# A change to a kernel

A Trainium2 kernel in raw Bass. Each change is traced through the code before it is run; then its result is given, and at the end why.

## The inputs

From the reference program:

~~~python
kernel_name = 'mk_gnn_preln_d1_gnn_r16_510f3c'
~~~

The reference program's inputs, by name, type and shape:

~~~text
x: float32 [6250, 128]
src: int32 [206250]
dst: int32 [206250]
L0_gnn_Wl0: float32 [256, 128]
L0_gnn_bl0: float32 [256]
L0_gnn_Wr0: float32 [256, 128]
L0_gnn_gamma0: float32 [256]
L0_gnn_beta0: float32 [256]
L0_gnn_Wl1: float32 [256, 256]
L0_gnn_bl1: float32 [256]
L0_gnn_Wr1: float32 [256, 256]
L0_gnn_gamma1: float32 [256]
L0_gnn_beta1: float32 [256]
L0_gnn_Wl2: float32 [128, 256]
L0_gnn_bl2: float32 [128]
L0_gnn_Wr2: float32 [128, 256]
~~~

## The kernel

This version passes the check below. Parts that the changes do not touch are left out, as marked.

~~~python
from contextlib import ExitStack
import concourse.bass as bass
from concourse import mybir
from concourse.alu_op_type import AluOpType as ALU
F32 = mybir.dt.float32
F16 = mybir.dt.float16
I32 = mybir.dt.int32
U32 = mybir.dt.uint32
ACT = mybir.ActivationFunctionType
AX = mybir.AxisListType
P = 128
GD = 2
BD = 250
GPB = BD // GD
HE = 64
GPS = 10
NST = -(-GPB // GPS)
NCELL = 3
EPS = 1e-5
S0 = 1024.0
GPH = 20
NHOT = 4
NBT = 4
NTAB = 8
NG1 = 4
NG2 = 2
WIN = 31
WT = (9, 9, 9, 10)
WE = 1280
RPG = 9
NGOT = 2
NEAR = 3
class Tally:
    def __init__(self):
        self.n = 0
    def up(self):
        self.n += 1
        return self.n
def gnn_program(nc, n_edges, x, pairs, dst_rows, samples, const_f, iota_h, WlT, WrT, vecs, out):
    N, F0 = x.shape
    E = n_edges
    EP = pairs.shape[0] * pairs.shape[1]
    R = dst_rows.shape[0]
    NA = -(-N // P)
    LAST = N - P * (NA - 1)
    NB = N // BD
    NT = -(-E // P)
    FULL = NA - 1
    assert N % BD == 0 and GPS * NA <= 512 and NT * P <= EP and NB >= NG1 + 4
    flat_pairs = pairs.rearrange("r c two -> (r c) two")
    pe, dve, act, pool, sp = nc.tensor, nc.vector, nc.scalar, nc.gpsimd, nc.sync
    batches = [(0, 1)]
    while batches[-1][1] < NB:
        batches.append((batches[-1][1], min(NB, batches[-1][1] + NBT)))
    batch_of = {c: q for q, (c0, c1) in enumerate(batches) for c in range(c0, c1)}
    def slot_uses(q, k):
        return sum(c1 - c0 > k for c0, c1 in batches[:q + 1])
    chores = {}
    for k, c in enumerate(range(*batches[1])):
        chores[5 + k] = ("shift", 1, c)
        chores[12 + k] = ("turn", 1, c)
# ... lines 62 to 78 stand in the diff
    quarter_from = {a0: k for k, (a0, _) in enumerate(quarters)}
    SPH = GPH // GPS
    NHB = -(-NST // SPH)
    groups = [(a0, min(4, FULL - a0), P) for a0 in range(0, FULL, 4)] + [(FULL, 1, LAST)]
    NG = len(groups)
    group_of = {a: g for g, (a0, n, _) in enumerate(groups) for a in range(a0, a0 + n)}
    vec_groups = [g for g in range(NG - 1) if g % 3 == 2]
    act_groups = [g for g in range(NG) if g not in vec_groups]
    ln_at = {(4 + g) if 4 + g < NST else NST + (4 + g - NST): g for g in range(NG)}
    xcuts = [FULL * k // 4 for k in range(4)] + [NA]
    x_parts = [[(a0, a1, r) for a0, a1, r in ((xcuts[k], min(xcuts[k + 1], FULL), P), (FULL, xcuts[k + 1], LAST))
                if a0 < a1] for k in range(4)]
    def step_groups(i):
        return min(GPS, GPB - GPS * i)
    def hot_of(t):
        return NHB * (t // NST) + t % NST // SPH
    def last_step(h):
        return NST * (h // NHB) + min(NST, SPH * (h % NHB) + SPH) - 1
    loose = list(range(NB - 2 - NG1, NB - 2))
    gathered = [[], loose, loose[0:NG2]]
    W = 8 * len(loose)
    wins = [[2 * loose.index(b) + h for b in gathered[layer] for h in range(2)] for layer in range(3)]
    gbase = [0, 0, len(wins[1])]
    rounds = [[(n, k, t) for n, k in enumerate(wins[layer]) for t in range(RPG)] for layer in range(3)]
    rbase = [0, 0, len(rounds[1])]
    rowf = [0, 512, 256]
    def tiles_of(t):
        return [(t, j) for j in range(4)] + ([(t + 1, 3)] if t == RPG - 1 else [])
    landed = {}
    n = [0] * NGOT
    for layer in (1, 2):
        for r, (_, _, t) in enumerate(rounds[layer]):
            n[r % NGOT] += 16 * len(tiles_of(t))
            landed[layer, r] = n[r % NGOT]
    orders = [list(range(NB))] + [[c for c in o if c not in gathered[layer]]
                                  for layer, o in ((1, list(range(NB))[::-1]), (2, list(range(NB))))]
    visits = [(layer, c) for layer in range(3) for c in orders[layer]]
    vbase = [0, NB, NB + len(orders[1])]
    visit_of = [{c: vbase[layer] + j for j, c in enumerate(orders[layer])} for layer in range(3)]
    slot_of = [{c: c % 2 for c in orders[0]}]
    for layer in (1, 2):
        first = slot_of[-1][orders[layer][0]]
        slot_of.append({c: (first + j) % 2 for j, c in enumerate(orders[layer])})
        assert all(slot_of[layer][c] == slot_of[layer - 1][c] for c in orders[layer][0:2])
    ring_in = {}
    for s in range(2):
        n = 0
        for layer in (1, 2):
            for j, c in enumerate(orders[layer]):
                if slot_of[layer][c] == s:
                    n += j >= 2
                    ring_in[layer, c] = 16 * n
    sweeps = [[], [], []]
    for layer in (1, 2):
        D = len(orders[layer])
        alone = D % 2 or 2 * (layer == 1)
        sweeps[layer] = [[j, j + 1] for j in range(0, D - alone, 2)] + [[j] for j in range(D - alone, D)]
    sweep_of = [{j: u for u, js in enumerate(k) for j in js} for k in sweeps]
    sbase = [0, 0, len(sweeps[1])]
    def swept(layer, u):
        return NB + sbase[layer] + u + 1
    def places(layer, u):
        js = sweeps[layer][u]
        t0 = NA * (js[0] - 2)
        if len(js) == 2:
            return [(t0 + 2 * a + part, a, (part,)) for a in range(NA) for part in range(2)]
        return [(t0 + a, a, (0, 1)) for a in range(NA)]
    dense_lin = [{}, {}, {}]
    for layer, a0 in ((1, NA // 4), (2, NA // 4)):
        o = orders[layer]
        for u, js in enumerate(sweeps[layer][1:]):
            for k, j in enumerate(sweeps[layer][u]):
                dense_lin[layer][NA * (js[0] - 2) + a0 + k * (NA if len(js) == 2 else NA // 4)] = [o[j]]
    dense_lin[1][NA * (len(orders[1]) - 3) + NA - 8] = [orders[1][-1]]
    dense_lin[2][NA * (len(orders[2]) - 3) + NA - 8] = [orders[2][-1]]
    begin = [0, NA - NA // 4, 2 * NA]
    ends_at = [0, NA * (len(orders[1]) - 2) - 12, NA * (len(orders[2]) - 2) - 40]
    take, fold, turn_at, lin_at, hot_at = ([{} for _ in range(3)] for _ in range(5))
    for layer in (1, 2):
        nh = len(rounds[layer]) + 2
# ... lines 159 to 183 left out
    firsts_steps = [t for t, (what, _, _) in chores.items() if what == "firsts"]
# ... lines 185 to 195 left out
    with ExitStack() as ctx:
# ... lines 197 to 233 left out
        firsts = sb("firsts", [P, NB])
# ... lines 235 to 334 left out
        tables = [None] + [nc.dram_tensor(f"table{k}", [N, rowf[k]], F16).ap() for k in (1, 2)]
# ... lines 336 to 360 left out
        def sync_layer0():
# ... lines 362 to 375 left out
            for c in range(NB + 1):
                if c >= 1:
                    rcb_load(c - 1)
                for t in range(NST * c, NST * (c + 1)):
                    what, q, _ = chores.get(t, ("", 0, 0))
# ... lines 381 to 445 left out
        def pool_layer0():
# ... lines 447 to 460 left out
            for t in range(NST * NB):
                what, q, _ = chores.get(t, ("", 0, 0))
                if what == "rows":
                    pool_rows(q)
                elif what == "windows":
                    pool_windows(q)
                elif what == "ends":
                    pool_ends(q)
                elif what == "place" and q > 1:
# ... lines 470 to 547 left out
        def act_layer0():
# ... lines 549 to 553 left out
            for c in range(NB + 1):
                for i in range(NST):
# ... lines 556 to 573 left out
                    what, q, b = chores.get(t, ("", 0, 0))
# ... lines 575 to 578 left out
                    elif what == "turn":
# ... lines 580 to 646 left out
        def dve_windows(q, own):
# ... lines 648 to 653 left out
            dve.scalar_tensor_tensor(firsts[:, c0:c1], row_i[:, c0:c1], 256.0, off[:, c0:c1],
# ... lines 655 to 753 left out
        def dve_hot(c, i):
# ... lines 755 to 762 left out
            for v, o, w in ((1, hot_src(h), P), (0, hot_pos(h), NA)):
                place = tab[:, c % NTAB, v, g0:g0 + 2 * q].rearrange("p (q t) -> p q t", t=2)
                ins = dve.tensor_tensor(o[:, 0:q, :, :], iota2[:, 0:w, :].unsqueeze(1).to_broadcast((P, q, w, 2)),
                                        place.unsqueeze(2).to_broadcast((P, q, w, 2)), ALU.is_equal)
# ... lines 767 to 838 left out
            dve.tensor_scalar(inverse.bitcast(F32), low.bitcast(F32), 2.0 ** -14, None, ALU.mult).then_inc(v_sums, 1)
        def dve_stats(layer, b):
            if layer == 0:
                dve.wait_ge(a_z, 2 * (b + 1))
            else:
                dve.wait_ge(v_z1, lins[1].index(b) + 1)
            for m in range(2):
                dve.bn_stats(st[:, m, b, :], Z[:, m, BD * b:BD * b + BD]).then_inc(v_stats, 1)
        def dve_last_stats():
            b = NB - 1
            for m in range(2):
                dve.wait_ge(a_z, 2 * NB - 1 + m)
                dve.bn_stats(st[:, m, b, :], Z[:, m, BD * b:BD * b + BD]).then_inc(v_stats, 1)
                dve.wait_ge(v_stats, 2 * NB - 1 + m)
                dve.bn_aggr(mv[:, m, :], st[:, m, 0:NB, :]).then_inc(v_aggr, 1)
        def dve_bases(own):
            dve.wait_ge(d_const, 16)
            dve.tensor_scalar(base_i[:, 0:1], thr[:, 0:1], 1.0 / GD, None, ALU.mult).then_inc(v_own, 1)
            dve.wait_ge(v_own, own.up())
            dve.tensor_scalar(base_i[:, 1:2], base_i[:, 0:1], 2, None, ALU.logical_shift_right).then_inc(v_own, 1)
            dve.wait_ge(v_own, own.up())
            dve.scalar_tensor_tensor(base[:, 0:1], base_i[:, 1:2], -4.0, base_i[:, 0:1], ALU.mult, ALU.add).then_inc(v_own, 1)
            dve.wait_ge(v_own, own.up())
            dve.tensor_scalar(base[:, 1:2], base[:, 0:1], float(WIN), float(BD * loose[0]),
                              ALU.mult, ALU.add).then_inc(v_own, 1)
            own.up()
            dve.tensor_scalar(base[:, 5:6], base[:, 0:1], 2.5, WIN - 0.5, ALU.is_ge, ALU.add).then_inc(v_own, 1)
            own.up()
            dve.tensor_scalar(base[:, 6:7], base[:, 0:1], 2.5, -60000.0, ALU.is_ge, ALU.mult).then_inc(v_own, 1)
            dve.wait_ge(v_own, own.up())
            dve.scalar_tensor_tensor(base[:, 2:3], base_i[:, 1:2], BD / 2.0, base[:, 1:2], ALU.mult, ALU.add).then_inc(v_own, 1)
            dve.wait_ge(v_own, own.up())
            dve.tensor_scalar(base[:, 3:4], base[:, 2:3], -1.0, None, ALU.mult).then_inc(v_own, 1)
            own.up()
            dve.tensor_scalar(base[:, 4:5], base[:, 2:3], -0.5, None, ALU.add).then_inc(v_own, 1)
            dve.wait_ge(v_own, own.up())
            dve.tensor_scalar(base[:, 6:7], base[:, 6:7], 30000.0, None, ALU.add).then_inc(v_own, 1)
            own.up()
            dve.memset(gt[:, :], 0.0).then_inc(v_base, 1)
        def dve_group_tables():
            for i, (b, out) in enumerate(((7, src_i), (2, loc))):
                dve.wait_ge(t_gtab, i + 1)
                dve.tensor_copy(out[:, :].rearrange("p (k t j) -> p t k j", t=10, j=4),
                                bank[b][:, 0:10 * W].rearrange("p (t k j) -> p t k j", t=10, j=4)).then_inc(v_src, 1)
        def dve_group_hot(layer, n):
            k = wins[layer][n]
            dve.wait_ge(v_src, 2)
            if gbase[layer] + n >= 2:
                dve.wait_ge(t_round, RPG * (gbase[layer] + n - 1))
            at = loc[:, 40 * k:40 * k + 40].rearrange("p (q t) -> p q t", t=2)
            dve.tensor_tensor(ghot(layer, n), iota2[:, 0:32, :].unsqueeze(1).to_broadcast((P, 20, 32, 2)),
                              at.unsqueeze(2).to_broadcast((P, 20, 32, 2)), ALU.is_equal).then_inc(v_ghot, 1)
        def dve_group_mean(layer, n, own):
            k = wins[layer][n]
            F = rowf[layer] // 2
            b = bank[sum_bank[layer]]
            mean = gsum[:, 0:F]
            dve.wait_ge(d_rcg, 64)
            dve.wait_ge(t_round, RPG * (gbase[layer] + n + 1))
            if gbase[layer] + n:
                dve.wait_ge(t_gturn, gbase[layer] + n)
            dve.tensor_scalar(mean, b[:, 0:F], rcg[:, k:k + 1], None, ALU.mult).then_inc(v_own, 1)
            dve.wait_ge(v_own, own.up())
            dve.scalar_tensor_tensor(mean, b[:, F:2 * F], rcg[:, k:k + 1], mean, ALU.mult, ALU.add).then_inc(v_gsum, 1)
        dve_own = Tally()
        def dve_layer0():
            own = dve_own
            dve_bases(own)
            dve_rows(0, own)
            dve_lnstats(0, own)
            dve_windows(0, own)
            dve_rows(1, own)
            dve_ends(0)
            dve_lnstats(1, own)
            dve_shift(0, 0)
            dve_tile(0)
            dve_place(0)
            dve_table(0, own)
            for c in range(NB + 1):
                for i in range(NST):
# ... lines 919 to 925 stand in the diff
                    elif t == 2:
                        dve_windows(1, own)
                        dve_lnstats(3, own)
                        dve_lnscales(own, 1)
                    elif t == 4:
                        dve_count(0, own)
                    elif t == 6:
                        dve.wait_ge(d_w, 16 * 7)
                        dve.tensor_scalar(wr[0][:, :, :], wr[0][:, :, :], 1.0 / S0, None, ALU.mult).then_inc(v_wr0, 1)
                    if t in ln_at and ln_at[t] in vec_groups:
                        dve_norm(ln_at[t])
                    what, q, b = chores.get(t, ("", 0, 0))
                    if what == "rows":
                        dve_rows(q, own)
                    elif what == "windows":
                        dve_windows(q, own)
                    elif what == "ends":
                        dve_ends(q)
                    elif what == "shift":
                        dve_shift(q, b)
                    elif what == "tile":
                        dve_tile(q)
                    elif what == "place" and q <= 1:
                        dve_place(q)
                    elif what == "table":
                        dve_table(q, own)
                    elif what == "count":
                        dve_count(q, own)
                    b = made0.get((c, i - (8 if c < NB else 4)))
                    if b is not None:
                        dve_stats(0, b)
                    if c == NB and i == 2:
                        heads = [c0 for c0, _ in batches]
                        dve.wait_ge(v_count, len(batches))
                        dve.tensor_copy(tot[:, NB:NB + 1], tot[:, 0:1]).then_inc(v_own, 1)
                        dve.wait_ge(v_own, own.up())
                        for c0 in heads[1:-1]:
                            dve.tensor_tensor(tot[:, NB:NB + 1], tot[:, NB:NB + 1], tot[:, c0:c0 + 1],
                                              ALU.add).then_inc(v_own, 1)
                            dve.wait_ge(v_own, own.up())
                        dve.tensor_tensor(tot[:, NB:NB + 1], tot[:, NB:NB + 1], tot[:, heads[-1]:heads[-1] + 1],
                                          ALU.add).then_inc(v_own, 1)
                        own.up()
                        parts_at = [batches[q][0] + 1 for q in range(len(batches)) if loose_part(q)]
                        dve.tensor_scalar(tot[:, NB + 1:NB + 2], tot[:, parts_at[0]:parts_at[0] + 1], -1.0, None,
                                          ALU.mult).then_inc(v_own, 1)
                        dve.wait_ge(v_own, own.up())
                        for k in parts_at[1:-1]:
                            dve.tensor_tensor(tot[:, NB + 1:NB + 2], tot[:, NB + 1:NB + 2], tot[:, k:k + 1],
                                              ALU.subtract).then_inc(v_own, 1)
                            dve.wait_ge(v_own, own.up())
                        dve.tensor_tensor(tot[:, NB + 1:NB + 2], tot[:, NB + 1:NB + 2],
                                          tot[:, parts_at[-1]:parts_at[-1] + 1], ALU.subtract).then_inc(v_tot, 1)
                    if (c, i) == (NB - 5, 4):
                        dve_norms(0, own)
                    elif (c, i) == (NB - 5, 10):
                        dve_absolute(1, own)
                    elif (c, i) == (NB - 4, 3):
                        dve_norms(1, own)
                    elif (c, i) == (NB - 4, 8):
                        dve_absolute(2, own)
                    elif (c, i) == (NB - 3, 9):
                        dve_spread(1, own)
                    elif (c, i) == (NB - 2, 9):
                        dve_spread(2, own)
                    elif (c, i) == (NB - 1, 9):
                        dve.wait_ge(t_isp, 1)
                        for m in range(2):
                            dve.tensor_copy(isp1[:, m:m + 1], bank[MISC0][:, 256 + P * m:256 + P * m + 1]).then_inc(v_isp, 1)
                    elif (c, i) == (NB, 4):
                        dve.wait_ge(t_isp, 2)
                        dve.tensor_copy(isp[:, :], bank[MISC0][:, P:P + 1]).then_inc(v_isp, 1)
            dve_mean(NB - 1, [AGG0], 1.0 / S0, NB)
            dve.wait_ge(t_tot, 1)
            dve.tensor_scalar(cut[:, 0:1], bank[5][:, 0:1], float(E), None, ALU.is_equal).then_inc(v_own, 1)
            dve.wait_ge(v_own, own.up())
            dve.scalar_tensor_tensor(flag[:, :], bank[5][:, 1:2], 0.0, cut[:, 0:1], ALU.is_equal, ALU.mult).then_inc(v_flag, 1)
            dve_last_stats()
        def pe_bank_read(t):
            pe.wait_ge(a_tab, turned_before(t))
# ... lines 1006 to 1019 left out
        def pe_ends(q, t):
# ... lines 1021 to 1024 left out
            pe.matmul(bank[MISC0][0:P - 1, 2 * P:2 * P + c1 - c0], ident[:, 1:P], firsts[:, c0:c1],
# ... lines 1026 to 1103 left out
        def pe_layer0():
# ... lines 1105 to 1107 left out
            for c in range(NB + 1):
                work = [(a, part) for a in range(NA) for part in range(2)]
                done = 0
                for i in range(NST):
# ... lines 1112 to 1124 left out
                    what, q, b = chores.get(t, ("", 0, 0))
                    if what == "turn":
                        pe_turn(q, b)
                    elif what == "firsts":
# ... lines 1129 to 1170 left out
        def general():
# ... lines 1172 to 1178 left out
            table = [nc.dram_tensor(f"rows{k}", [N, w], F32).ap() for k, w in enumerate((P, 2 * P, 2 * P))]
            rows = parts[:, :].bitcast(F32).rearrange("p (a f) -> p a f", a=NA)
# ... lines 1181 to 1196 left out
            def sync_general():
# ... lines 1198 to 1206 left out
                for layer in range(3):
# ... lines 1208 to 1211 left out
                    for a0, a1, r in ((0, FULL, P), (FULL, NA, LAST)):
                        src = X[0:r, a0:a1, :] if layer == 0 else rows[0:r, a0:a1, :]
                        sp.dma_start(table[layer][a0 * P:a0 * P + (a1 - a0) * r, :]
                                     .rearrange("(a p) f -> p a f", p=r), src).then_inc(g_tab, 16)
                sp.wait_ge(g_tab, 16 * 6)
                for a0, a1, r in ((0, FULL, P), (FULL, NA, LAST)):
                    sp.dma_start(rows[0:r, a0:a1, 0:P], x[a0 * P:a0 * P + (a1 - a0) * r, :]
# ... lines 1219 to 1223 left out
            def pool_general():
                quiet(pool)
                for layer in range(3):
                    pool.wait_ge(g_tab, 32 * (layer + 1))
                    for c in range(NB):
                        with pool.Fori(0, NT) as i:
# ... lines 1230 to 1233 left out
                            pool.indirect_dma_start(
                                out=gen_g[:, 0:P * nk[layer]], out_offset=None, in_=table[layer],
# ... lines 1236 to 1241 left out
            def dve_general():
# ... lines 1243 to 1293 left out
                for a in range(NA):
# ... lines 1295 to 1304 left out
                    dve.scalar_tensor_tensor(dd[0:r, a % 4, 0, :], dd[0:r, a % 4, 0, :], sm[0:r, 2, a:a + 1],
                                             rows[0:r, a, 0:P], ALU.subtract, ALU.add).then_inc(g_fin, 1)
            def act_general():
# ... lines 1308 to 1310 left out
                for layer in range(3):
# ... lines 1312 to 1324 left out
                    for a in range(NA):
# ... lines 1326 to 1329 left out
                        else:
                            act.copy(rows[0:r, a, :], bank[0][0:r, 0:256]).then_inc(g_row, 1)
# ... lines 1332 to 1671 left out
        ends = {}
        u = 0
        for j in range(2, D2):
            ends[j] = []
            for p in fin_places[j]:
# ... lines 1677 to 1681 left out
                ends[j] += fin_at[p]
        ends[D2] = list(range(u, len(units)))
# ... lines 1684 to 1689 left out
        def sync_layer2():
# ... lines 1691 to 1696 left out
            for u in range(len(sweeps[2])):
                after = sweeps[2][u + 1] if u + 1 < len(sweeps[2]) else []
                for k in range(4):
                    for j in after:
                        block_load(2, j, k)
                    if u and k == 1 and len(sweeps[2][u]) == 2:
                        for i in ends[sweeps[2][u][0]]:
# ... lines 1704 to 1706 left out
                if u:
                    for i in ends[sweeps[2][u][-1]]:
                        out_store(i)
            for i in ends[D2]:
# ... lines 1711 to 1725 left out
        def act_layer2():
# ... lines 1727 to 1745 left out
            act_logs(ends[D2])
# ... lines 1747 to 1784 left out
        def dve_layer2():
# ... lines 1786 to 1803 left out
            dve_finals(ends[D2], own)
# ... lines 1805 to 1821 left out
        def pe_layer2():
# ... lines 1823 to 1848 left out
            pe_finals(ends[D2])
# ... lines 1850 to 1865 left out
def kernel(**inputs):
# ... lines 1867 to 1873 left out
    N = x.shape[0]
# ... lines 1875 to 1879 left out
    NB = N // BD
# ... lines 1881 to 1913 left out
~~~

## The check

Each version is built for the chip and then run in the instruction-level simulator with its race detector on. The run must end, and the outputs must be finite and agree with the reference within bounds. A version can fail by a data race, a semaphore race, a deadlock, NaN or inf, wrong values, a read of memory that it has not written, or a refusal by the build. The simulator fills memory that was never written with NaN and refuses most reads of bytes that still belong to an earlier tile.

## Change 1, to the kernel above

~~~diff
--- before.py
+++ after.py
@@ -62,17 +62,18 @@
     chores.update({3: ("ends", 1, 0), 9: ("tile", 1, 0), 10: ("place", 1, 0), 11: ("table", 1, 0)})
     for q in range(1, len(batches)):
         t0 = NST * batches[q][0]
-        scans, rows, reads = ((11, 12, 14, 15), 18, (24, 25, 27, 28)) if q == 1 else ((3, 5, 8, 10), 14, (17, 19, 22, 24))
+        scans, rows, reads, shift = ((11, 12, 14, 15), 18, (24, 25, 27, 28), 40) if q == 1 else \
+            ((2, 4, 6, 8), 14, (19, 21, 23, 25), 38)
         chores[t0 + 9] = ("count", q, 0)
         if q + 1 < len(batches):
             for k, c in enumerate(range(*batches[q + 1])):
                 chores[t0 + scans[k]] = ("sample", q + 1, c)
                 chores[t0 + reads[k]] = ("row", q + 1, c)
-                chores[t0 + 38 + k] = ("shift", q + 1, c)
-                chores[t0 + (48, 49, 50, 54)[k]] = ("turn", q + 1, c)
-            chores.update({t0 + rows: ("rows", q + 1, 0), t0 + 30: ("windows", q + 1, 0), t0 + 31: ("firsts", q + 1, 0),
-                           t0 + 34: ("ends", q + 1, 0), t0 + 42: ("tile", q + 1, 0), t0 + 43: ("place", q + 1, 0),
-                           t0 + 47: ("table", q + 1, 0)})
+                chores[t0 + shift + k] = ("shift", q + 1, c)
+                chores[t0 + (47, 49, 50, 54)[k]] = ("turn", q + 1, c)
+            chores.update({t0 + rows: ("rows", q + 1, 0), t0 + shift - 9: ("windows", q + 1, 0), t0 + shift - 7: ("firsts", q + 1, 0),
+                           t0 + shift - 3: ("ends", q + 1, 0), t0 + shift + 4: ("tile", q + 1, 0),
+                           t0 + shift + 5: ("place", q + 1, 0), t0 + 46: ("table", q + 1, 0)})
     chores[2] = ("firsts", 1, 0)
     turn_step = {c: t for t, (what, _, c) in chores.items() if what == "turn"}
     quarters = [(NA * k // 4, NA * (k + 1) // 4) for k in range(4)]
@@ -919,7 +920,7 @@
                     t = NST * c + i
                     if c < NB and i % SPH == 0:
                         dve_hot(c, i)
-                    if c >= 2 and i == 2:
+                    if c >= 2 and i == (4 if c < NB else 2):
                         dve_mean(c - 2, [AGG0], 1.0 / S0, c - 1)
                     if t == 0:
                         dve_lnstats(2, own)
~~~

### Trace

1. The diff by hunk.
   - Hunk 1, first part: for q >= 2 `scans` goes from (3, 5, 8, 10) to (2, 4, 6, 8) and `reads` from (17, 19, 22, 24) to (19, 21, 23, 25). A new `shift` is 40 for q = 1 and 38 otherwise.
   - Hunk 1, second part: the first "turn" goes from 48 to 47. windows becomes shift-9 (31 or 29, was 30), firsts shift-7 (33 or 31, was 31), ends shift-3 (37 or 35, was 34), tile shift+4 (44 or 42), place shift+5 (45 or 43), table 46 (was 47). It touches only the dict `chores`, read by the sync, pool, scalar, vector and tensor loops, and `turn_step`, derived from it.
   - Hunk 2: `dve_mean(c - 2, [AGG0], ...)` goes from i == 2 to i == 4 for c < NB. It touches bank AGG0 and the place of that instruction on the vector queue.

2. Constants. GPB = 250 // 2 = 125, so NST = ceil(125 / 10) = 13 and SPH = 2. `batches` is (0,1), (1,5), (5,9), (9,13) and so on, capped at NB. So t0 = 13, 65, 117 for q = 1, 2, 3. A full batch spans 52 steps, so offset 52 of batch q is offset 0 of batch q+1.

3. `chores` has one entry per step: `chores[t] = (...)` replaces whatever was there, and each loop reads `chores.get(t, ...)` once. Does any step get two chores inside one batch?
   - q = 1, in order: count 9; sample 11, 12, 14, 15; rows 18; row 24, 25, 27, 28; windows 31; firsts 33; ends 37; shift 40 to 43; tile 44; place 45; table 46; turn 47, 49, 50, 54. All differ.
   - q >= 2: sample 2, 4, 6, 8; count 9; rows 14; row 19, 21, 23, 25; windows 29; firsts 31; ends 35; shift 38 to 41; tile 42; place 43; table 46; turn 47, 49, 50, 54. All differ.
   Within one batch the lists are free of repeats.

4. Does an offset beyond 51 land on the next batch's chores? Only the last turn does, at 54, which is offset 2 of the next batch. Before the change the scans for q >= 2 began at 3, so offset 2 was free. After it, `scans[0]` is 2.
   - q = 1, k = 3, c = 8: `chores[t0 + (47, 49, 50, 54)[k]] = ("turn", q + 1, c)` writes `chores[67] = ("turn", 2, 8)`.
   - q = 2, k = 0, c = 9: `chores[t0 + scans[k]] = ("sample", q + 1, c)` writes `chores[65 + 2] = chores[67] = ("sample", 3, 9)`.
   The loop runs q upward, so the sample write comes later and the turn of block 8 is gone. For q = 2 the turn of block 12 sits at 117 + 2 = 119, and q = 3 overwrites it when a batch 4 exists. The same happens at each further boundary followed by another batch.

5. Is NB large enough for the collision? It needs `q + 1 < len(batches)` at q = 2, so four batches and NB >= 10. `assert ... NB >= NG1 + 4` gives at least 8. But `ln_at` has the branch `NST + (4 + g - NST)` for 4 + g >= 13, that is a group number of 9 or more. If used, FULL is over 32 and N over 4096, so NB is at least 17. `GPS * NA <= 512` allows NA up to 51, so NB up to 26. A small NB of 8 or 9 would escape, but the structure points well above it.

6. Is the lost turn made up elsewhere? In the tensor loop `if what == "turn": pe_turn(q, b)` is the printed call, and in the scalar loop `elif what == "turn":` is its partner. Both key on `chores`. The initial assignments `chores[12 + k]` cover batch 1 only. Block 8 therefore has no turn on either engine, at step 67 or later. Since the engines read the same dict, both drop it together, so there is no mismatch between them at step 67 itself.

7. What does a turn feed? `dve_hot(c, i)` reads `tab[:, c % NTAB, v, ...]`, and `pe_bank_read` waits `pe.wait_ge(a_tab, turned_before(t))`, so `a_tab` counts turns finished by the scalar engine. Block 8's slot is 8 % 8 = 0, last filled for block 0. The wait in `dve_hot`, in the lines left out before its loop, is not shown. `tab` must be ordered across scalar and vector engines, so a wait on a turn count per block is the expected form.

8. With such a count, run block 8 by hand. It starts at step 13 * 8 = 104. Turns of blocks 5, 6, 7 stood at steps 13 + 47 = 60, 62, 63; block 8's is missing. The next turn is block 9's at 65 + 47 = 112. At step 104 the vector queue would wait for one more increment than has been issued. The tensor engine's steps of block 8 need the hot tiles made by that vector call, and it issues turn 9 only at step 112, behind them. The Trainium skill's page on the big picture says engines meet only through semaphores, each with its own instruction stream; nothing gets round the blocked instruction. Tensor waits on vector, vector on a turn behind tensor: a standstill.

9. Alternatives. If the hidden wait used no count, slot 0 would give block 0's table: finite wrong values. If a hidden line indexes `turn_step[8]`, building raises a key error. Neither line is visible; the count form fits `turned_before(t)` and the numbered waits used everywhere else.

10. Hunk 2: could moving `dve_mean` to i = 4 block by itself? For c < NB, i = 4 also hosts `dve_hot` (4 % 2 == 0), which precedes it. The body of `dve_mean` and the tensor wait for AGG0 are left out, so this place stays open but is later than nothing found above: c = 2 means step 30. At c = NB the old i = 2 is kept. The moved windows and ends chores keep their order sample, rows, row, windows, firsts, ends, shift, tile, place, table, turn.

11. Weighing. The overwritten turn of block 8 is certain on any schedule once NB >= 10. The missing `a_tab` increment most likely stops vector, tensor and scalar engines around step 104. Stale-table wrong values and a key error at build rank behind, and a pass needs an NB of 8 or 9. The forecast is a deadlock.

Verdict before the run: it deadlocks (chance of passing: 4 in 100).

### Result

The version deadlocked.

~~~text
DeadlockException: Deadlock detected!
simulate(): machine quiescent with 8 timeline(s) still parked — deadlock:
  Core 0: DVE waits for PE, PE waits for DVE.
  The program has branches, so an instruction said to be still to come may never run.
  Core 0: DVE is stuck at I-2211 (TensorScalarPtr, kernel.py:669): t_turn (Sem209) is 8 and must be >= 9. PE I-6655 (Matmult, kernel.py:1020) would add 1, but comes 266 instructions after I-6371, where PE is stuck; 12 more instructions would add to it.
  Core 0: PE is stuck at I-6371 (EventSemaphore, just before kernel.py:1039): v_hot (Sem158) is 56 and must be >= 57. DVE I-2216 (TensorTensor, kernel.py:766) would add 1, but comes 3 instructions after I-2211, where DVE is stuck; 118 more instructions would add to it.
  Core 0: SP is stuck at I-106 (DMACopy, kernel.py:386): a_cells (Sem196) is 104 and must be >= 117. ACT I-952 (TensorCopy, kernel.py:564) would add 1, but comes 1 instruction after I-951, where ACT is stuck; 220 more instructions would add to it.
  Core 0: PL is stuck at I-361 (TensorScalarPtr, kernel.py:429): v_shift (Sem154) is 9 and must be >= 13. DVE I-2211 (TensorScalarPtr, kernel.py:669) would add 1, but DVE is stuck at it; 15 more instructions would add to it.
  Core 0: ACT is stuck at I-951 (EventSemaphore, just before kernel.py:564): t_cells (Sem210) is 208 and must be >= 210. PE I-6390 (Matmult, kernel.py:1039) would add 1, but comes 19 instructions after I-6371, where PE is stuck; 441 more instructions would add to it.
~~~

## Trying a fix

Step 4 names the fault: at step 67 sample 9 replaces turn 8. Hence `t_turn` is 8, not 9; DVE I-2211, likely block 9's shift at step 103, blocks, and PE lacks `v_hot` 57. Restoring the first scan to offset 3 frees offset 2 and keeps the turns.

~~~diff
--- before.py
+++ after.py
@@ -64,5 +64,5 @@
         t0 = NST * batches[q][0]
         scans, rows, reads, shift = ((11, 12, 14, 15), 18, (24, 25, 27, 28), 40) if q == 1 else \
-            ((2, 4, 6, 8), 14, (19, 21, 23, 25), 38)
+            ((3, 4, 6, 8), 14, (19, 21, 23, 25), 38)
         chores[t0 + 9] = ("count", q, 0)
         if q + 1 < len(batches):
~~~

Offset 3 is free in every later batch, so the turns at offset 54 survive and `t_turn` can reach 9 before step 103. Samples at 3 and 4 become neighbours, as batch 1's 11 and 12 already are. Batch 3's shift, tile, table and turn at the new offsets were never reached, nor was the last block; a hidden race or wait there is the remaining risk. A pass is likely. Chance of passing: 83 in 100.

The patched version passed the check.

The run confirms that freeing offset 2 removes the deadlock; the patched version was not run on a chip. This cures the fault and gives up only the first scan's move from 3 to 2. The last entry of the turn tuple was another place to mend.

"were never reached" is false of the shift, at which the cause itself puts the blocked DVE. That I-2211 is the shift rests on a line left out, 669, and on the message that it would add to `v_shift`, which stands at 9. For q >= 2 the shift's offset 38 is not new either, nor are tile 42, place 43 and turns 49, 50 and 54.

## Why change 1 failed

The deciding rule comes from the code: `chores` keeps one entry per step, and a later assignment replaces an earlier one without an error. Before the change, no chore of the following batch began early enough to share a step with the last turn, which runs past its batch's end. A chip would hang too: the instruction that should increment was never issued.

The trace in hindsight. The verdict before the run was right. Step 4 decided it.

Step 8 is false in "At step 104 the vector queue would wait": DVE stops at I-2211, likely the shift at step 103, ahead of the hot of 104. Step 11 is false in "The missing `a_tab` increment": the wait that fails is on `t_turn`. Step 1 is false in "It touches only the dict `chores`" with `turn_step`: the printed `firsts_steps` is derived from `chores` as well, though the failure does not rest on it.

Steps 7 and 8 rested on left-out waits and guessed their form. Tensor waiting on vector, and the next turn at 112, hold.

The result settles step 5's doubt. The `v_hot` increments, 56 + 119 = 175 = 25 × 7, imply 25 blocks. Losing the turns of blocks 8, 12, 16 and 20 leaves 21, which agrees with the message's 8 + 1 + 12.

The message also sets aside step 9's stale table and key error. The moved `dve_mean` of step 10 stays in the patched version, which passes; the overwrite does not.

To carry over. When offsets in a dict-built schedule change, check that no two chores share a step, within a batch and, for offsets that run past its period (here 52 steps), with the next batch, since a repeated key silently drops a chore and its increments.
